# A change to a kernel

A Trainium2 kernel in raw Bass. Each change is traced through the code before it is run; then its result is given, and at the end why.

## The inputs

From the reference program:

~~~python
kernel_name = 'mk_xattn_ffn_d1_seqx_r4_91c804'
~~~

The reference program's inputs, by name, type and shape:

~~~text
x: float32 [4, 1024, 256]
ctx_1024: float32 [4, 77, 256]
mask_SxS2_ik0: int32 [1024, 77]
L0_xattn_Wq: float32 [256, 256]
L0_xattn_bq: float32 [256]
L0_xattn_Wk: float32 [256, 256]
L0_xattn_bk: float32 [256]
L0_xattn_Wv: float32 [256, 256]
L0_xattn_bv: float32 [256]
L0_xattn_Wo: float32 [256, 256]
L0_xattn_bo: float32 [256]
L0_ffn_gate_weight: float32 [32, 256]
L0_ffn_e_score_correction_bias: float32 [32]
L0_ffn_experts_gate_up: float32 [32, 256, 256]
L0_ffn_experts_down: float32 [32, 256, 128]
L0_ffn_shared_gate_w: float32 [256, 256]
L0_ffn_shared_up_w: float32 [256, 256]
L0_ffn_shared_down_w: float32 [256, 256]
~~~

## The kernel

This version passes the check below. Parts that the changes do not touch are left out, as marked.

~~~python
import concourse.bass as bass
from concourse import mybir
from contextlib import ExitStack
import itertools
import numpy as np
B, S, D = 4, 1024, 256
C, H, DH = 77, 16, 16
E, I, TOPK = 32, 128, 6
NG, GS, TOPG = 8, 4, 4
SI = 256
P = 128
KT = D // P
NT = B * S // P
SB = S // P
ROUTE_SCALE = 2.5
EPS = 1e-5
HC = H * C
NCH = -(-HC // P)
PV = DH + 1
HCOLS = 4 * C
MASKED = -float(2 ** 60)
REGION = B * S + P
SHARE = B * S // P
TAKEN, FIRST_TAKEN = -3.0e38, 3.0e38
ROWS = P + E * REGION
NTB = -(-((B * S * TOPK + E * (P - 1)) // P) // 16) * 16
RX = 12
RY = 8
YP = RY // 2
PARTS = (0, 4, 16, NT)
RG = 10
ADD0 = 24
OUT0 = ADD0 + 3
NPR = NTB // 2
UA, UB = 4, 8
WORK = 13056
PACED = NT - 3
OFFS = (2, 4, 6)
LATE = [t for t in range(NT) if t >= NT - B or t % ((NT - B) // B) in OFFS]
EARLY = [t for t in range(NT) if t not in LATE]
NPL = len(LATE) // 2
U0 = NT + 4 - NPL // 2
NX = len(LATE)
def chunk_head(c):
    return min(P * c // C, H - 3)
CONST = {}
def _const_layout():
    at = 0
    for name, n in (("ident", P), ("submask", 2), ("vmask", NCH * 3), ("half_neg", E), ("ones", P),
                    ("iota", E), ("regcol", 2), ("third", 3), ("tri", P), ("rep", HCOLS),
                    ("shares", E), ("step", 2 * NT + 2)):
        CONST[name] = (at, at + n)
        at += n
    return at
NCONST = _const_layout()
NFIRST = CONST["iota"][0]
def constants():
    c = np.zeros((P, NCONST + NTB), np.float32)
    def put(name, a):
        lo, hi = CONST[name]
        c[:, lo:hi] = a
    p = np.arange(P)[:, None]
    put("ident", np.eye(P))
    put("submask", (p % 32) // DH == np.arange(2)[None])
    vm = np.zeros((P, NCH, 3))
    for ch in range(NCH):
        row = ch * P + np.arange(P)
        for j in range(3):
            vm[:, ch, j] = (row // C == chunk_head(ch) + j) & (row < HC)
    put("vmask", vm.reshape(P, -1))
    put("iota", np.arange(E)[None])
    put("regcol", np.concatenate([P + REGION * p, E * (P + REGION * p) + p - (E - 1)], 1))
    c[:, NCONST:] = np.arange(NTB)[None] + 1
    put("third", p == np.arange(3)[None])
    put("half_neg", -0.5)
    put("tri", p < np.arange(P)[None])
    put("ones", 1.0)
    put("rep", p == np.arange(HCOLS)[None] % C)
    put("shares", np.where(p < (REGION - P * SHARE) // SHARE, 2 * SHARE, SHARE) * np.arange(E)[None]
# ... lines 80 to 86 left out
def build(nc, x, mask, wq, wk, wv, wo, bqk, bvo, ctx_t, gate_w, gate_b, egu, edn, sgu, sdn, const_in, ids_in, out):
    fp32, bf16, i32, u32 = mybir.dt.float32, mybir.dt.bfloat16, mybir.dt.int32, mybir.dt.uint32
    ALU, ACT, AX = mybir.AluOpType, mybir.ActivationFunctionType, mybir.AxisListType
    rows = nc.dram_tensor("rows", (ROWS, D), fp32, kind="Internal").ap()
    yrows = nc.dram_tensor("yrows", (NTB * P, D), fp32, kind="Internal").ap()
    tabd = nc.dram_tensor("tabd", (5, E, NT), fp32, kind="Internal").ap()
    with ExitStack() as ctx:
        def sb(name, shape, dt=fp32):
            return ctx.enter_context(nc.sbuf_tensor(name, shape, dt))
        S_ = {}
        def sem(name):
            S_[name] = ctx.enter_context(nc.semaphore(name))
            return S_[name]
# ... lines 100 to 164 left out
        bo_p = wgu[:, S:S + 3 * P]
        x1w = wdn[:, (E - NX) * D:]
        at = 0
        for shape in ([P, 2, D],) * 6 + ([P, 2, NCH * P], [P, NCH, P], [P, 4, D], [P, KT, D], [P, KT, D], [P, KT, E],
# ... lines 169 to 181 left out
        def late_pair(p):
            t0, t1 = LATE[2 * p:2 * p + 2]
            return store.rearrange("p (t d) -> p t d", t=NT)[:, t0:t1 + 1:t1 - t0, :]
        def x1_pair(p):
            t = LATE[2 * p]
            if t >= NT - B:
                return vbf[:, t - (NT - B):t - (NT - B) + 2, 0:D]
            return x1w[:, (B + 2 * p) * D:(B + 2 * p + 2) * D].rearrange("p (b d) -> p b d", b=2)
        def late_ps(p, part):
            return sc_ps[:, 2 * (1 - p % 2) + part, :]
# ... lines 192 to 223 left out
        bank = [ctx.enter_context(nc.psum_tensor(f"bank{i}", [P, 512], fp32)) for i in range(4, 8)]
        sc_ps = ctx.enter_context(nc.psum_tensor("sc_ps", [P, 4, 512], fp32))
# ... lines 226 to 240 left out
        VB = (4, 6, 7, 4, 6)
# ... lines 242 to 260 left out
        def need(eng, name, t, per=1):
            eng.wait_ge(S_[name], (t + 1) * per)
        def freed(eng, name, t, ring, per=1):
            if isinstance(t, int) and t < ring:
                return
            eng.wait_ge(S_[name], (t - (ring - 1)) * per)
        def stored(eng, m, s):
            if s:
                eng.wait_ge(scat[m], s * 16 * TOPK)
# ... lines 270 to 275 left out
        def const(name):
            lo, hi = CONST[name]
            return cst[:, lo:hi]
        block = ctx.enter_context(nc.Block())
        LEAD, LAG = 1, 6
        def over_tiles(step):
            for n in range(-LEAD, NT + LAG):
                def tile(lag, n=n):
                    t = n - lag
                    return (t, t % UA, t // B) if 0 <= t < NT else None
                step(tile, n)
        def at_tile(tile, lag, stage):
            got = tile(lag)
            if got is not None:
                stage(*got)
        def over_pairs(step):
            for n in range(-1, NPR + 2):
                def tile(lag, n=n):
                    i = n - lag
                    return (i, i % UB, i // UB) if 0 <= i < NPR else None
# ... lines 296 to 301 left out
        def stored_before(t):
            return min(NTB, ((t + 1) * P * TOPK + E * (P - 1)) // P)
        @block.sync
        def _(sp):
# ... lines 306 to 311 left out
                             x[:, s * P:(s + 1) * P, :].rearrange("b p d -> p b d")).then_inc(ld_x[s], 16)
                if s == 0:
                    sp.dma_start(cst[:, NFIRST:NCONST], const_in[:, NFIRST:NCONST]).then_inc(S_["ld_mask"], 16)
                    sp.dma_start(maskw[0:C, :], mask).then_inc(S_["ld_mask"], 16)
            sp.dma_start(jrow, const_in[:, NCONST:NCONST + NTB]).then_inc(S_["ld_s"], 16)
            need(sp, "pad_ready", 0)
            sp.dma_start(wsgu[:, :, :], sgu.rearrange("(k p) n -> p k n", p=P)).then_inc(S_["ld_s"], 16)
            sp.dma_start(wsdn[:, :, :], sdn.rearrange("(k p) n -> p k n", p=P)).then_inc(S_["ld_s"], 16)
            def ld_down(e0):
                sp.dma_start(wdn[:, e0 * D:(e0 + 4) * D].rearrange("p (e n) -> p e n", e=4),
                             edn[e0:e0 + 4].rearrange("e p n -> p e n")).then_inc(S_["ld_edn"], 16)
            def ld_experts(t, m, s):
                need(sp, "x1", t)
                if t == 0:
                    need(sp, "wg_free", 0)
                if t < E // 2:
                    e0 = 2 * t
                    sp.dma_start(wgu[:, e0 * 512:(e0 + 2) * 512].rearrange("p (e k n) -> p e k n", e=2, k=KT),
                                 egu[e0:e0 + 2].rearrange("e (k p) n -> p e k n", p=P)).then_inc(S_["ld_egu"], 16)
                elif t < E // 2 + (E - NX) // 4:
                    if t == E // 2:
                        sp.wait_ge(S_["kbd_ready"], 2)
                        need(sp, "vbd_ready", 0, B + NCH)
                        sp.wait_ge(S_["bo_parts"], 9)
                    ld_down(4 * t - 2 * E)
            ahead = rows[0:E * REGION, :].rearrange("(e r) d -> r e d", r=REGION)
            def st_pads(t, m, s):
                if t >= NT - E // 4:
                    e0 = 4 * (t - NT + E // 4)
                    sp.dma_start(ahead[0:P, e0:e0 + 4, :],
                                 padrow[:, :].unsqueeze(1).broadcast_to([P, 4, D])).then_inc(pads_st, 16)
            def step(tile, n):
                at_tile(tile, 0, ld_experts)
                at_tile(tile, 0, st_pads)
            over_tiles(step)
            need(sp, "sbase", len(EARLY) - 1)
            ld_down(E - NX)
            for i in range(1, NX // 4):
                sp.wait_ge(S_["base"], 2 * i)
                ld_down(E - NX + 4 * i)
            need(sp, "tab", 0)
            sp.dma_start(tabd.rearrange("q e t -> e q t"),
                         tab[0:E, NT:6 * NT].rearrange("e (q t) -> e q t", q=5)).then_inc(S_["tab_st"], 16)
            need(sp, "tab_st", 0, 16)
            sp.dma_start(pc[:, :, :], tabd[0:2].rearrange("q e t -> q (e t)").rearrange("q (p c) -> p q c", p=P)
                         ).then_inc(S_["tab_ld"], 16)
            sp.wait_ge(S_["table"], 2)
            sp.wait_ge(pads_st, 16 * E // 4)
            for one in scat:
                sp.wait_ge(one, 16 * TOPK * NT // 4)
            sp.wait_ge(S_["gap"], TOPK * PACED)
            starts = {}
            def ld_tile(j):
                if j % UB == 0:
                    for i, r in enumerate(load_table(mybir.EngineType.SP, 2, j, UB, ROWS - P)):
                        starts[j + i] = r
                if j >= RX:
                    need(sp, "xeT_ps", (j - RX) // 2)
                sp.dma_start(xe[:, j % RX, :], rows[bass.ds(starts.pop(j), P), :]).then_inc(ld_xe[j % RX], 16)
            def st_rows(j):
                need(sp, "ye", j // 2)
                if j >= RY:
                    sp.wait_ge(y_st[j % RY], 16 * (j // RY))
                sp.dma_start(yrows[j * P:(j + 1) * P, :],
                             ye[:, (j // 2) % YP, (j % 2) * D:(j % 2 + 1) * D]).then_inc(y_st[j % RY], 16)
            def st_out(t):
                need(sp, "part", t, TOPK)
                b, s = t % B, t // B
                sp.dma_start(out[b, s * P:(s + 1) * P, :], outb[:, t % 3, :]).then_inc(out_sts[t % 3], 16)
            def ld_bc(q, to):
                sp.dma_start(to.rearrange("p e t -> p (e t)"), tabd[q:q + 1].rearrange("q e t -> q (e t)").broadcast_to([P, E * NT])
                             ).then_inc(S_["bc_ld"], 16)
            for j in range(RX):
                ld_tile(j)
            need(sp, "base", NPL - 1)
            ld_bc(2, bcA)
            ld_bc(4, bcB)
            for n in range(OUT0 + NT * TOPK // 2):
                if n == 3:
                    need(sp, "yaddr", 1)
                    ld_bc(3, bcB)
                if n < NPR:
                    for j in (2 * n, 2 * n + 1):
                        st_rows(j)
                    for j in (2 * n + RX, 2 * n + RX + 1):
                        if j < NTB:
                            ld_tile(j)
                t, part = divmod(n - OUT0, TOPK // 2)
                if part == TOPK // 2 - 1 and t >= 0:
                    st_out(t)
            for i in range(3):
                sp.wait_ge(out_sts[i], 16 * len(range(i, NT, 3)))
        @block.gpsimd
        def _(pool):
            pool.memset(padrow[:, :], 0.0).then_inc(S_["pad_ready"], 1)
            pool.memset(probs[:, :, HC:NCH * P], 0.0).then_inc(S_["probs_zero"], 1)
            pool.memset(selcum[:, :], 0.0).then_inc(S_["selcum"], 1)
            pool.memset(gmax[:, NG:], FIRST_TAKEN).then_inc(S_["top_ends"], 1)
            pool.memset(masked[:, E:], FIRST_TAKEN).then_inc(S_["top_ends"], 1)
            need(pool, "ld_const", 0, 16)
            def inverse_part(i):
                mine = slice(PARTS[i], PARTS[i + 1])
                need(pool, "var1_ready", i)
                pool.tensor_tensor(rstd1[:, mine], tmp1[:, 0, mine], const("half_neg")[:, 0:PARTS[i + 1] - PARTS[i]],
                                   ALU.pow).then_inc(S_["rstd1_ready"], 1)
            inverse_part(0)
            inverse_part(1)
            def late_inverse(t, m, s):
                if t == 1:
                    inverse_part(2)
            gaps = itertools.count()
            def gap(dead):
                done = next(gaps)
                if done:
                    pool.wait_ge(S_["gap"], done)
                pool.memset(dead, 0.0).then_inc(S_["gap"], 1)
# ... lines 428 to 447 left out
            def step(tile, n):
                at_tile(tile, 0, inverse_std(NT - 1, NT))
                at_tile(tile, 3, scatter(0))
                at_tile(tile, 0, inverse_std(NT - 2, NT - 1))
                at_tile(tile, 3, scatter(1))
                at_tile(tile, 0, inverse_std(0, NT - 2))
                at_tile(tile, 0, late_inverse)
            over_tiles(step)
            def gather(t):
                n = stored_before(t)
                need(pool, "dest2", t)
                for k in range(TOPK):
# ... lines 460 to 470 left out
                    pool.indirect_dma_start(yg[:, g % RG, :], None, yrows[0:n * P, :],
                                            bass.IndirectOffsetOnAxis(ap=dest[:, t, k:k + 1], axis=0)
                                            ).then_inc(ld_y[g % RG], 16)
            need(pool, "base", NPL - 1)
            for t in range(NT):
                gather(t)
        @block.scalar
        def _(a):
# ... lines 479 to 488 left out
            def ev_v(pair):
                def stage(t, m, s):
                    if t == 0:
                        need(a, "v_ps", 2 * pair + 1)
                        a.activation(vrows[0:C, 2 * pair:2 * pair + 2, :].rearrange("p b d -> p (b d)"),
                                     bank[2 + pair][0:C, :], ACT.Copy).then_inc(S_["vrows"], 1)
                return stage
# ... lines 496 to 501 left out
            def ev_xT(t, m, s):
                need(a, "xT_ps", t)
                freed(a, "q_ps", t, 2)
                a.activation(xnT[:, m % 2, :].rearrange("p (k n) -> p k n", k=KT), xT_ps, ACT.Copy).then_inc(S_["xnT"], 1)
            def ev_q(t, m, s):
                need(a, "q_ps", t)
                freed(a, "scores", t, 2)
                for h in range(2):
                    last = a.activation(qT[:, m % 2, h * P:(h + 1) * P], q_ps[:, h * P:(h + 1) * P], ACT.Identity,
                                        bias=bias_qk[:, h:h + 1])
                last.then_inc(S_["qT"], 1)
            def exps(t, m, s):
                need(a, "score_sub", t)
                a.activation(probs[:, m % 2, 0:HC], probs[:, m % 2, 0:HC], ACT.Exp,
                             scale=float(DH) ** -0.5).then_inc(S_["probs"], 1)
            def ev_pT(f):
                def stage(t, m, s):
                    need(a, f"pT_ps{f}", t)
                    if t >= 1:
                        a.wait_ge(S_["pv"], 3 * (t - 1) + f + 1)
                    n = min(4, NCH - 4 * f)
                    a.activation(pTf[:, 4 * f * P:(4 * f + n) * P], pT_ps[f][:, 0:n * P], ACT.Copy).then_inc(S_[f"pT{f}"], 1)
                return stage
            def ev_oT(t, m, s):
                need(a, "oT_ps", t)
                freed(a, "y_ps", t, 2)
                a.activation(oT[:, m % 2, :], oT_ps, ACT.Copy).then_inc(S_["oT"], 1)
            def ev_x2T(t, m, s):
                need(a, "x2T_ps", t)
                a.activation(store[:, t * D:(t + 1) * D].rearrange("p (k n) -> p k n", k=KT), x2T_ps,
                             ACT.Copy).then_inc(S_["xn2T"], 1)
            def half_tanh(t, m, s):
                if t in EARLY:
                    need(a, "up_ps", EARLY.index(t))
                    a.activation(store[:, t * D:(t + 1) * D], gate_ps, ACT.Tanh, scale=0.5).then_inc(S_["th"], 1)
            def gate_exp(t, m, s):
                need(a, "logits", t)
                freed(a, "gate_add", t, 2)
                a.activation(gexp[:, m % 2, :], lg_ps, ACT.Exp, scale=-1.0).then_inc(S_["gate_exp"], 1)
            def late_tanh(p):
                need(a, "lup_ps", p)
                a.activation(late_pair(p), late_ps(p, 0).rearrange("p (b d) -> p b d", b=2), ACT.Tanh, scale=0.5).then_inc(S_["lth"], 1)
            def late_even(n):
                if U0 <= n < U0 + NPL // 2:
                    late_tanh(2 * (n - U0))
            def late_odd(n):
                if U0 < n <= U0 + NPL // 2:
                    late_tanh(2 * (n - U0) - 1)
            def step(tile, n):
                at_tile(tile, 2, ev_pT(1))
                at_tile(tile, 1, exps)
                at_tile(tile, 0, ev_q)
                at_tile(tile, 4, ev_x2T)
                at_tile(tile, 5, half_tanh)
                late_odd(n)
                at_tile(tile, -1, norm1)
                at_tile(tile, 1, ev_pT(2))
                at_tile(tile, 4, gate_exp)
                at_tile(tile, -1, ev_xT)
                at_tile(tile, -1, ev_v(0))
                at_tile(tile, -1, ev_v(1))
                at_tile(tile, 2, ev_oT)
                at_tile(tile, 1, ev_pT(0))
                late_even(n)
            over_tiles(step)
            for one in scat:
                a.wait_ge(one, 16 * TOPK * NT // 4)
            a.wait_ge(S_["ld_egu"], 16 * (E // 2))
            a.wait_ge(S_["table"], 2)
            def ev_xeT(i, m, q):
                need(a, "xeT_ps", i)
                freed(a, "gu_ps", i, 2)
                a.activation(xeT[:, m % 2, :], ps8[m % 2], ACT.Copy).then_inc(S_["xeT"], 1)
            def silu(i, m, q):
                need(a, "gu_ps", i)
                freed(a, "hid", i, 2)
                a.activation(act[:, m % 2, :].rearrange("p (w n) -> p w n", w=2),
                             ps8[2 + m % 2].rearrange("p (w n) -> p w n", w=2)[:, :, 0:I], ACT.Silu).then_inc(S_["act"], 1)
            named = {}
            def lay_weights(i, m, q):
                if m == 0:
                    for w, e in enumerate(load_table(mybir.EngineType.Activation, 0, 2 * i, 2 * UB, E - 1)):
                        if w % 2 == 1:
                            named[2 * i + w] = e
                freed(a, "gu_ps", i, 2)
                if i == 0:
                    need(a, "base", NPL - 1)
                a.activation(wst[1][m % 2], wgu[:, bass.ds(named.pop(2 * i + 1) * 512, 512)], ACT.Copy).then_inc(S_["laid1"], 1)
            def ev_ye(i, m, q):
                need(a, "ye_ps", i)
                if i == 0:
                    need(a, "base", NPL - 1)
                if i >= YP:
                    for w in range(2):
                        a.wait_ge(y_st[(2 * i + w) % RY], 16 * ((2 * i + w) // RY))
                a.activation(ye[:, i % YP, :], ps8[6 + m % 2], ACT.Copy).then_inc(S_["ye"], 1)
            def pstep(tile, n):
                at_tile(tile, -1, ev_xeT)
                at_tile(tile, -1, lay_weights)
                at_tile(tile, 0, silu)
                at_tile(tile, 1, ev_ye)
            over_pairs(pstep)
        @block.tensor
        def _(pe):
# ... lines 606 to 623 left out
            def v_last(t, m, s):
                if t == 0:
                    v_row(3)
            def v_chunks(c0, c1):
                def stage(t, m, s):
                    if t:
                        return
                    if c0 == 0:
                        need(pe, "vrows", 0, 2)
                    for c in range(c0, c1):
                        off, n0 = c * P % C, chunk_head(c) * DH
                        if c >= 6:
                            pe.wait_ge(S_["vbd_ready"], B + c // 2 * 2 - 4)
                        mm(vchunk[c].rearrange("p (b n) -> p b n", b=B), const("rep")[0:C, off:off + P],
                           vrows[0:C, :, n0:n0 + 3 * DH], start=True, stop=True).then_inc(S_["vchunk_ps"], 1)
                return stage
# ... lines 640 to 679 left out
            def tr_p(f):
                def stage(t, m, s):
                    if f == 0:
                        read_out(pe, "o", t, -1)
                    if f == 1:
                        read_out(pe, "gate_exp", t, -3)
                        if 1 <= t <= 2:
                            read_out(pe, "pT1", t, -1)
                    if f == 2:
                        need(pe, "probs", t)
                        if t == 0:
                            need(pe, "probs_zero", 0)
                            pe.wait_ge(S_["vbd_ready"], B + NCH)
                        read_out(pe, "x1", t, -2)
                        if 1 <= t <= 1:
                            read_out(pe, "pT2", t, -1)
                    for c in range(4 * f, min(4 * f + 4, NCH)):
                        last = nc.tensor.transpose(pT_ps[f][:, (c % 4) * P:(c % 4 + 1) * P],
                                                   probs[:, m % 2, c * P:(c + 1) * P], ident)
                    last.then_inc(S_[f"pT_ps{f}"], 1)
                return stage
            def pv(f):
                def stage(t, m, s):
                    need(pe, f"pT{f}", t)
                    if f == 0:
                        read_out(pe, "pT0", t, 0)
                    for c in range(4 * f, min(4 * f + 4, NCH)):
                        n0 = chunk_head(c) * PV
                        last = mm(pv_ps[:, n0:n0 + 3 * PV], pT[:, c, :], vbd[:, m, c, :, :].rearrange("p a b -> p (a b)"),
                                  start=c == 0, stop=c == NCH - 1, skip_group_check=True)
                    last.then_inc(S_["pv"], 1)
                return stage
# ... lines 712 to 764 left out
                last.then_inc(S_["up_ps"], 1)
            def dn(t, m, s):
                if t not in EARLY:
                    return
                need(pe, "hidt", EARLY.index(t), 2)
                need(pe, "score_sub0", t + 5)
                for k in range(KT):
                    last = mm(dn_ps, store[:, t * D + k * P:t * D + (k + 1) * P], wsdn[:, k, :], start=k == 0,
                              stop=k == KT - 1)
                last.then_inc(S_["dn_ps"], 1)
            def late_up(p):
                xs = late_pair(p).rearrange("p b (k n) -> p b k n", k=KT)
                if p == 0:
                    need(pe, "score_sub", NT - 1)
                elif p == 1:
                    need(pe, "hidt", len(EARLY) - 1, 2)
                    need(pe, "sbase", len(EARLY) - 1)
                else:
                    need(pe, "lhid", p - 2, 2)
                for part in (1, 0):
                    if part == 0 and p >= 2:
                        need(pe, "base", p - 2)
                    for h in range(2):
                        for k in range(KT):
                            last = mm(late_ps(p, part).rearrange("p (b h n) -> p b h n", b=2, h=KT)[:, :, h, :],
                                      wsgu[:, k, part * SI + h * P:part * SI + (h + 1) * P],
                                      xs[:, :, k, :], start=k == 0, stop=k == KT - 1)
                last.then_inc(S_["lup_ps"], 1)
            def late_down(p):
                need(pe, "lhid", p, 2)
                for b in range(2):
                    t = LATE[2 * p + b]
                    for k in range(KT):
                        last = mm(late_ps(p, 0)[:, b * D:(b + 1) * D],
                                  store[:, t * D + k * P:t * D + (k + 1) * P], wsdn[:, k, :],
                                  start=k == 0, stop=k == KT - 1)
                last.then_inc(S_["ldn"], 1)
            def late_a(n):
                if U0 <= n < U0 + NPL // 2:
                    late_up(2 * (n - U0))
            def late_b(n):
                if U0 < n < U0 + NPL // 2:
                    late_down(2 * (n - U0) - 1)
            def late_c(n):
                if U0 <= n < U0 + NPL // 2:
                    late_up(2 * (n - U0) + 1)
                    late_down(2 * (n - U0))
            def count_chosen(t0, t1):
                for t in range(t0, t1):
                    last = mm(cum_ps, sel[:, t, :], stepb[:, NT - t:2 * NT + 1 - t], start=t == 0, stop=t == NT - 1)
                if t1 == NT:
                    last.then_inc(S_["cum_ps"], 1)
            def count_early(t, m, s):
                if t == NT - 1:
                    count_chosen(0, NT - 2)
            def count_last(t, m, s):
                if t == NT - 1:
                    count_chosen(NT - 2, NT)
            def step(tile, n):
                at_tile(tile, 4, gate)
                at_tile(tile, 0, qk)
                at_tile(tile, -1, tr_x)
                at_tile(tile, -1, v_last)
                at_tile(tile, 0, v_chunks(0, 6))
                at_tile(tile, 2, tr_o)
                at_tile(tile, 1, tr_p(0))
                at_tile(tile, 1, tr_p(1))
                at_tile(tile, -1, q_proj)
                late_a(n)
                at_tile(tile, 2, o_proj)
                at_tile(tile, 3, tr_x2)
                at_tile(tile, 0, v_chunks(6, NCH))
                at_tile(tile, 4, up)
                at_tile(tile, 5, dn)
                at_tile(tile, 4, count_early)
                at_tile(tile, 1, pv(0))
                at_tile(tile, 1, pv(1))
                at_tile(tile, 1, pv(2))
                late_b(n)
                at_tile(tile, 4, rank)
                at_tile(tile, 4, count_last)
                late_c(n)
                at_tile(tile, 0, tr_p(2))
            over_tiles(step)
            def number_blocks():
                need(pe, "fresh", 0)
                mm(pos_ps, const("tri")[0:E, 0:E], fresh[0:E, :], start=True, stop=False)
                mm(pos_ps, const("ones")[0:E, 0:E], begun[0:E, 0:NT], start=False,
                   stop=True).then_inc(S_["pos_ps"], 1)
            def lay_table():
                for c in range(E * NT // P):
                    need(pe, "named", c)
                    last = mm(sch_ps, const("ones")[:, 0:1], oh[:, c, :], start=c == 0, stop=c == E * NT // P - 1)
                last.then_inc(S_["sch_ps"], 1)
            number_blocks()
            late_down(NPL - 1)
            lay_table()
            pe.wait_ge(S_["table"], 2)
            need(pe, "base", NPL - 1)
            def tr_xe(i, m, q):
                for w in range(2):
                    j = 2 * i + w
                    pe.wait_ge(ld_xe[j % RX], (j // RX + 1) * 16)
                    for k in range(KT):
                        last = nc.tensor.transpose(ps8[m % 2][:, (2 * w + k) * P:(2 * w + k + 1) * P],
                                                   xe[:, j % RX, k * P:(k + 1) * P], ident)
                last.then_inc(S_["xeT_ps"], 1)
            expert = {}
            def gate_up(i, m, q):
                if m == 0:
                    for w, e in enumerate(load_table(mybir.EngineType.PE, 0, 2 * i, 2 * UB, E - 1)):
                        expert[2 * i + w] = e
                need(pe, "xeT", i)
                freed(pe, "hid", i, 2)
                for w in range(2):
                    need(pe, f"laid{w}", i)
                    for g in range(2):
                        for k in range(KT):
                            last = mm(ps8[2 + m % 2][:, (2 * w + g) * P:(2 * w + g + 1) * P],
                                      wst[w][m % 2][:, k * 2 * I + g * I:k * 2 * I + (g + 1) * I],
                                      xeT[:, m % 2, (2 * w + k) * P:(2 * w + k + 1) * P], start=k == 0, stop=k == KT - 1)
                last.then_inc(S_["gu_ps"], 1)
            def down(i, m, q):
                need(pe, "hid", i)
                freed(pe, "ye", i, 2)
                if i == 0:
                    pe.wait_ge(S_["ld_edn"], 16 * (E // 4))
                for w in range(2):
                    e = expert.pop(2 * i + w)
                    last = mm(ps8[6 + m % 2][:, w * D:(w + 1) * D], hid[:, m % 2, w * P:(w + 1) * P],
                              wdn[:, bass.ds(e * D, D)], start=True, stop=True)
                last.then_inc(S_["ye_ps"], 1)
            def pstep(tile, n):
                at_tile(tile, -1, tr_xe)
                at_tile(tile, 0, gate_up)
                at_tile(tile, 1, down)
            over_pairs(pstep)
        @block.vector
        def _(v):
# ... lines 904 to 1002 left out
            def four(half):
                return sc_ps[:, 2 * half:2 * half + 2, 0:HCOLS].rearrange("p r (h c) -> p r h c", h=4)
            def row_max(half):
                def stage(t, m, s):
                    need(v, "scores", t)
                    red(mx4[:, 2 * half:2 * half + 2, :], four(half), AX.X, ALU.max).then_inc(S_[f"score_max{half}"], 1)
                return stage
            def shift(half):
                def stage(t, m, s):
                    need(v, f"score_max{half}", t)
                    if half == 0:
                        freed(v, "pT_ps1", t, 2)
                    last = tt(probs[:, m % 2, 0:HC].rearrange("p (r h c) -> p r h c", r=4, h=4)[:, 2 * half:2 * half + 2],
                              four(half), mx4[:, 2 * half:2 * half + 2, :].unsqueeze(3).broadcast_to([P, 2, 4, C]),
                              ALU.subtract)
                    last.then_inc(S_[("score_sub0", "score_sub")[half]], 1)
                return stage
            pvv = pv_ps.rearrange("p (h n) -> p h n", h=H)
            def inverse_sums(t, m, s):
                need(v, "pv", t, 3)
                v.reciprocal(rsum[:, :], pvv[:, :, DH]).then_inc(S_["o_rcp"], 1)
# ... lines 1024 to 1033 left out
            def x1_stats(t, m, s):
                need(v, "x1", t)
                v.bn_stats(stats2[:, :], x1_at(t)).then_inc(S_["stats2"], 1)
            def x1_mean_var(t, m, s):
                need(v, "stats2", t)
                v.bn_aggr(mv2[:, m % 2, :], stats2[:, :]).then_inc(S_["mv2"], 1)
# ... lines 1040 to 1049 left out
            def gate_add(t, m, s):
                need(v, "gate_exp", t)
                ts(gsum[:, :], gexp[:, m % 2, :], 1.0, None, ALU.add).then_inc(S_["gate_add"], 1)
            def sigmoid(t, m, s):
                need(v, "gate_add", t)
                v.reciprocal(score[:, m % 2, :], gsum[:, :]).then_inc(S_["score"], 1)
            def corrected(t, m, s):
                need(v, "score", t)
                tt(sfc[:, :], score[:, m % 2, :], gbias[:, :], ALU.add).then_inc(S_["sfc"], 1)
            def group_max(t, m, s):
                need(v, "sfc", t)
                red(gmax[:, 0:NG], sfc[:, :].rearrange("p (g n) -> p g n", g=NG), AX.X, ALU.max).then_inc(S_["group"], 1)
            def group_top(t, m, s):
                v.wait_ge(S_["group"], 3 * t + 1)
                v.max(gtop[:, :], gmax[:, :]).then_inc(S_["group"], 1)
            def group_take(t, m, s):
                v.wait_ge(S_["group"], 3 * t + 2)
                v.match_replace(gleft[:, :], gtop[:, :], gmax[:, :], TAKEN).then_inc(S_["group"], 1)
# ... lines 1068 to 1073 left out
            def expert_top(t, m, s):
                v.wait_ge(S_["expert"], 3 * t + 1)
                v.max(etop[:, :], masked[:, :]).then_inc(S_["expert"], 1)
            def expert_take(t, m, s):
                v.wait_ge(S_["expert"], 3 * t + 2)
                v.match_replace(eleft[:, :], etop[:, :], masked[:, :], TAKEN).then_inc(S_["expert"], 1)
            def expert_select(t, m, s):
                v.wait_ge(S_["expert"], 3 * t + 3)
                ts(sel[:, t, :], eleft[:, 0:E], TAKEN, None, ALU.is_equal).then_inc(S_["sel"], 1)
            def chosen_scores(t, m, s):
                v.wait_ge(S_["expert"], 3 * t + 3)
                v.scalar_tensor_tensor(wsel[:, t, :], eleft[:, 0:E], TAKEN, score[:, m % 2, :], ALU.is_equal, ALU.mult)
            def gated(i):
                def stage(t, m, s):
                    if t not in EARLY:
                        return
                    mine = store[:, t * D:(t + 1) * D]
                    if i == 0:
                        need(v, "th", EARLY.index(t))
                        v.scalar_tensor_tensor(mine, mine, 1.0, gate_ps, ALU.add, ALU.mult).then_inc(S_["hidt"], 1)
                    else:
                        v.wait_ge(S_["hidt"], 2 * EARLY.index(t) + 1)
                        v.scalar_tensor_tensor(mine, mine, 0.5, up_ps, ALU.mult, ALU.mult).then_inc(S_["hidt"], 1)
                return stage
            def add_shared(t, m, s):
                if t in EARLY:
                    need(v, "dn_ps", EARLY.index(t))
                    tt(store[:, t * D:(t + 1) * D], dn_ps, x1_at(t), ALU.add).then_inc(S_["sbase"], 1)
            def place_chosen(t, m, s):
                need(v, "rank", t)
                tt(place[:, :, t], rk_ps, sel[:, t, :], ALU.mult).then_inc(S_["place"], 1)
            def count_on(t, m, s):
                need(v, "rank", t)
                tt(selcum[:, :], selcum[:, :], sel[:, t, :], ALU.add).then_inc(S_["selcum"], 1)
            def place_index(t, m, s):
                need(v, "place", t)
                v.max(dest[:, t, :], place[:, :, t]).then_inc(S_["dest"], 1)
            def late_hidden(p):
                need(v, "lth", p)
                v.scalar_tensor_tensor(late_pair(p), late_pair(p), 1.0, late_ps(p, 0).rearrange("p (b d) -> p b d", b=2), ALU.add, ALU.mult).then_inc(S_["lhid"], 1)
                v.wait_ge(S_["lhid"], 2 * p + 1)
                v.scalar_tensor_tensor(late_pair(p), late_pair(p), 0.5, late_ps(p, 1).rearrange("p (b d) -> p b d", b=2), ALU.mult, ALU.mult).then_inc(S_["lhid"], 1)
            def late_base(p):
                need(v, "ldn", p)
                tt(late_pair(p), late_ps(p, 0).rearrange("p (b d) -> p b d", b=2), x1_pair(p), ALU.add).then_inc(S_["base"], 1)
            def late_middle(n):
                if U0 < n < U0 + NPL // 2:
                    late_base(2 * (n - U0 - 1))
                    late_hidden(2 * (n - U0) - 1)
            def late_end(n):
                if U0 < n < U0 + NPL // 2:
                    late_base(2 * (n - U0) - 1)
                if U0 <= n < U0 + NPL // 2:
                    late_hidden(2 * (n - U0))
            def step(tile, n):
                at_tile(tile, 5, expert_take)
                at_tile(tile, 6, count_on)
                at_tile(tile, 1, row_max(1))
                at_tile(tile, 1, shift(1))
                at_tile(tile, 1, late_values)
                at_tile(tile, 1, late_bias)
                at_tile(tile, 1, late_stats)
                at_tile(tile, 5, expert_select)
                at_tile(tile, 3, residual)
                at_tile(tile, 3, x1_stats)
                at_tile(tile, 5, chosen_scores)
                at_tile(tile, 5, gated(0))
                at_tile(tile, 6, add_shared)
                at_tile(tile, 5, gated(1))
                at_tile(tile, 5, place_chosen)
                at_tile(tile, 2, inverse_sums)
                at_tile(tile, 2, normalise)
                at_tile(tile, 3, x1_mean_var)
                at_tile(tile, 4, gate_add)
                at_tile(tile, 3, x1_var_eps)
                at_tile(tile, 5, place_index)
                late_middle(n)
                at_tile(tile, 4, sigmoid)
                at_tile(tile, 3, norm2)
                at_tile(tile, 4, corrected)
                at_tile(tile, 0, row_max(0))
                at_tile(tile, 4, group_max)
                at_tile(tile, 0, shift(0))
                at_tile(tile, 4, group_top)
                at_tile(tile, 4, group_take)
                at_tile(tile, 4, mask_groups)
                at_tile(tile, 4, expert_top)
                late_end(n)
            over_tiles(step)
            v.memset(tab[0:E, 0:NT], 0.0).then_inc(S_["sch"], 1)
            v.memset(run[0:E, :, 0:NT], 0.0).then_inc(S_["sch"], 1)
            pos1, row, code, a_old, a_new = (tab[0:E, (1 + i) * NT:(2 + i) * NT] for i in range(5))
            back, lack, differ = moved[0:E, 0:NT + 1], moved[0:E, NT + 1:NT + 2], moved[0:E, NT + 2:2 * NT + 2]
            total = begun[0:E, NT:NT + 1]
            begun_int = begun_i[0:E, :].bitcast(i32)
            def begin_blocks():
                need(v, "cum_ps", 0)
                ts(begun_int, cum_ps, float(P - 1), None, ALU.add).then_inc(S_["sch"], 1)
                v.wait_ge(S_["sch"], 3)
                ts(begun_int, begun_int, 7, None, ALU.logical_shift_right).then_inc(S_["sch"], 1)
                v.wait_ge(S_["sch"], 4)
                v.tensor_copy(begun[0:E, :], begun_int).then_inc(S_["sch"], 1)
                v.wait_ge(S_["sch"], 5)
                v.scalar_tensor_tensor(lack, total, float(P), cum_ps[:, NT:NT + 1], ALU.mult,
                                       ALU.subtract).then_inc(S_["sch"], 1)
                tt(fresh[0:E, :], begun[0:E, 1:NT + 1], begun[0:E, 0:NT], ALU.subtract).then_inc(S_["fresh"], 1)
                ts(thr[0:E, :], begun[0:E, 0:NT], float(P), const("regcol")[0:E, 0:1], ALU.mult,
                   ALU.add).then_inc(S_["sch"], 1)
                ts(code, begun[0:E, 0:NT], float(P * E), const("regcol")[0:E, 1:2], ALU.mult,
                   ALU.add).then_inc(S_["sch"], 1)
                v.wait_ge(S_["sch"], 8)
                ts(back, begun[0:E, :], total, lack, ALU.is_equal, ALU.mult).then_inc(S_["sch"], 1)
                v.wait_ge(S_["sch"], 9)
                v.scalar_tensor_tensor(row, back[:, 1:NT + 1], -float(E), code, ALU.mult, ALU.add).then_inc(S_["sch"], 1)
                tt(thr[0:E, :], thr[0:E, :], back[:, 0:NT], ALU.subtract).then_inc(S_["sch"], 1)
                v.scalar_tensor_tensor(differ, back[:, 1:NT + 1], -float(P), back[:, 0:NT], ALU.add,
                                       ALU.subtract).then_inc(S_["sch"], 1)
            def follow_blocks():
                need(v, "pos_ps", 0)
                v.scalar_tensor_tensor(pos1, pos_ps, 1.0, fresh[0:E, :], ALU.add, ALU.mult).then_inc(S_["sch"], 1)
                before = tab[0:E, 0:2 * NT]
                for i in range(5):
                    v.wait_ge(S_["sch"], i + 13)
                    after = run[0:E, i % 2, :]
                    tt(after[:, NT:2 * NT], before[:, NT:2 * NT], before[:, NT - 2 ** i:2 * NT - 2 ** i],
                       ALU.max).then_inc(S_["sch"], 1)
                    before = after
                last = before[:, NT - 1:2 * NT - 1]
                v.wait_ge(S_["sch"], 18)
                v.scalar_tensor_tensor(a_old, last, float(P), thr[0:E, :], ALU.mult, ALU.subtract).then_inc(S_["sch"], 1)
                tt(apart[0:E, :], pos1, last, ALU.subtract).then_inc(S_["sch"], 1)
                v.wait_ge(S_["sch"], 20)
                v.scalar_tensor_tensor(a_new, apart[0:E, :], float(P), differ, ALU.mult, ALU.add).then_inc(S_["tab"], 1)
            def name_blocks():
                need(v, "tab_ld", 0, 16)
                v.wait_ge(S_["ld_s"], 48)
                for c in range(E * NT // P):
                    ts(oh[:, c, :], jrow, pc[:, 0, c:c + 1], pc[:, 1, c:c + 1], ALU.is_equal,
                       ALU.mult).then_inc(S_["named"], 1)
            def read_table():
                need(v, "sch_ps", 0)
                ts(codes[:, 0:NTB], sch_ps, float(E - 1), None, ALU.add).then_inc(S_["sch"], 1)
                v.wait_ge(S_["sch"], 21)
                ts(table[:, 0:NTB], codes[:, 0:NTB], E - 1, None, ALU.bitwise_and).then_inc(S_["table"], 1)
                ts(table[:, 2 * P:2 * P + NTB], codes[:, 0:NTB], 5, None, ALU.logical_shift_right).then_inc(S_["table"], 1)
            def address_rows(i):
                if i == 0:
                    v.wait_ge(S_["bc_ld"], 32)
                    v.scalar_tensor_tensor(bcA, place[:, :, :], float(E), bcA, ALU.mult, ALU.is_ge).then_inc(S_["yaddr"], 1)
                    return
                need(v, "yaddr", i - 1)
                if i == 1:
                    tt(bcA, bcA, bcB, ALU.mult).then_inc(S_["yaddr"], 1)
                if i == 2:
                    v.wait_ge(S_["bc_ld"], 48)
                    tt(bcA, bcA, bcB, ALU.add).then_inc(S_["yaddr"], 1)
                if i == 3:
                    tt(bcA, bcA, place[:, :, :], ALU.add).then_inc(S_["yaddr"], 1)
                if i == 4:
                    v.scalar_tensor_tensor(place[:, :, :], place[:, :, :], 0.0, bcA, ALU.is_gt,
                                           ALU.mult).then_inc(S_["yaddr"], 1)
            def address_slots(t0, t1):
                if t0 == 0:
                    need(v, "yaddr", 0, 5)
                    for one in scat:
                        v.wait_ge(one, 16 * TOPK * NT // 4)
                for t in range(t0, t1):
                    v.max(dest[:, t, :], place[:, :, t]).then_inc(S_["dest2"], 1)
            begin_blocks()
            late_base(NPL - 2)
            late_hidden(NPL - 1)
            follow_blocks()
            late_base(NPL - 1)
            red(wnorm[:, 0, :], wsel[:, :, :], AX.X, ALU.add).then_inc(S_["wnorm"], 1)
            v.wait_ge(S_["wnorm"], 1)
            ts(wnorm[:, 1, :], wnorm[:, 0, :], 1e-20, None, ALU.add).then_inc(S_["wnorm"], 1)
            v.wait_ge(S_["wnorm"], 2)
            v.reciprocal(wnorm[:, 2, :], wnorm[:, 1, :]).then_inc(S_["wnorm"], 1)
            v.wait_ge(S_["wnorm"], 3)
            ts(wnorm[:, 0, :], wnorm[:, 2, :], ROUTE_SCALE, None, ALU.mult).then_inc(S_["wnorm"], 1)
            v.wait_ge(S_["wnorm"], 4)
            name_blocks()
            read_table()
            v.wait_ge(S_["table"], 2)
            v.wait_ge(S_["ld_egu"], 16 * (E // 2))
            def hidden(i, m, q):
                need(v, "act", i)
                freed(v, "ye_ps", i, 2)
                tt(hid[:, m % 2, :].rearrange("p (w n) -> p w n", w=2), act[:, m % 2, :].rearrange("p (w n) -> p w n", w=2),
                   ps8[2 + m % 2].rearrange("p (w n) -> p w n", w=2)[:, :, I:2 * I], ALU.mult).then_inc(S_["hid"], 1)
            def slot_weights(t):
                freed(v, "slotw", t, 1, 3)
                tt(eqk[:, :, :], place[:, :, t].unsqueeze(1).broadcast_to([P, TOPK, E]),
                   dest[:, t, 0:TOPK].unsqueeze(2).broadcast_to([P, TOPK, E]), ALU.is_equal).then_inc(S_["slotw"], 1)
                v.wait_ge(S_["slotw"], 3 * t + 1)
                v.scalar_tensor_tensor(eqk[:, :, :], eqk[:, :, :], wnorm[:, 0, t:t + 1],
                                       wsel[:, t, :].unsqueeze(1).broadcast_to([P, TOPK, E]), ALU.mult,
                                       ALU.mult).then_inc(S_["slotw"], 1)
                v.wait_ge(S_["slotw"], 3 * t + 2)
                if t >= 2:
                    need(v, "part", t - 2, TOPK)
                red(slotw[:, t % 2, 0:TOPK], eqk[:, :, :], AX.X, ALU.add).then_inc(S_["slotw"], 1)
            def add_rows(t, k):
                g = t * TOPK + k
                if k == 0:
                    v.wait_ge(S_["slotw"], 3 * t + 3)
                    if t >= 3:
                        v.wait_ge(out_sts[t % 3], 16 * (t // 3))
                else:
                    v.wait_ge(S_["part"], g)
                v.wait_ge(ld_y[g % RG], 16 * (g // RG + 1))
                so_far = store[:, t * D:(t + 1) * D] if k == 0 else outb[:, t % 3, :]
                v.scalar_tensor_tensor(outb[:, t % 3, :], yg[:, g % RG, :], slotw[:, t % 2, k:k + 1], so_far, ALU.mult,
                                       ALU.add).then_inc(S_["part"], 1)
            def combine(n):
                for g in (2 * (n - ADD0), 2 * (n - ADD0) + 1):
                    t, k = divmod(g, TOPK)
                    if 0 <= t < NT:
                        if k == 0:
                            slot_weights(t)
# ... lines 1294 to 1302 left out
            ADDRESS = (1, 2, 6, 7, 8)
# ... lines 1304 to 1318 left out
def kernel(x, ctx_1024, mask_SxS2_ik0, L0_xattn_Wq, L0_xattn_bq, L0_xattn_Wk, L0_xattn_bk, L0_xattn_Wv, L0_xattn_bv,
# ... lines 1320 to 1341 left out
    aps = [nc.dram_tensor(n, a.shape, mybir.dt.from_np(a.dtype), kind="ExternalInput").ap() for n, a in arrays.items()]
    out = nc.dram_tensor("out", (B, S, D), mybir.dt.float32, kind="ExternalOutput").ap()
# ... lines 1344 to 1346 left out
~~~

## The check

Each version is built for the chip and then run in the instruction-level simulator with its race detector on. The run must end, and the outputs must be finite and agree with the reference within bounds. A version can fail by a data race, a semaphore race, a deadlock, NaN or inf, wrong values, a read of memory that it has not written, or a refusal by the build. The simulator fills memory that was never written with NaN and refuses most reads of bytes that still belong to an earlier tile. The race detector takes semaphore waits and drains, with what follows from them, as order. Queue order serves between TensorE's matmuls and transposes, except in the row-tile case below; on another engine it does not order a compute instruction's write after an earlier compute instruction's read, whatever the distance. It also counts as data races, when nothing orders them, two engines on one PSUM bank and 32-partition quadrant, reads included; two matmuls from different row tiles of one tiling mode into one bank and quadrant; and two Pool instructions in which different Q7 cores both read or both write the same 16 partitions, the cores being counted from each operand's start partition. A wait on an engine's compute instruction covers its earlier compute instructions. Most reads of SBUF or PSUM bytes last written under another tensor's name are refused, padding included.

## Change 1, to the kernel above

~~~diff
--- before.py
+++ after.py
@@ -39,7 +39,8 @@
 LATE = [t for t in range(NT) if t >= NT - B or t % ((NT - B) // B) in OFFS]
 EARLY = [t for t in range(NT) if t not in LATE]
 NPL = len(LATE) // 2
-U0 = NT + 4 - NPL // 2
+LOOPED = 4
+U0 = NT + 4 - LOOPED
 NX = len(LATE)
 def chunk_head(c):
     return min(P * c // C, H - 3)
@@ -541,19 +542,16 @@
             def late_tanh(p):
                 need(a, "lup_ps", p)
                 a.activation(late_pair(p), late_ps(p, 0).rearrange("p (b d) -> p b d", b=2), ACT.Tanh, scale=0.5).then_inc(S_["lth"], 1)
-            def late_even(n):
-                if U0 <= n < U0 + NPL // 2:
-                    late_tanh(2 * (n - U0))
-            def late_odd(n):
-                if U0 < n <= U0 + NPL // 2:
-                    late_tanh(2 * (n - U0) - 1)
+            def late_act(n):
+                if U0 < n <= U0 + LOOPED:
+                    late_tanh(n - 1 - U0)
             def step(tile, n):
                 at_tile(tile, 2, ev_pT(1))
                 at_tile(tile, 1, exps)
                 at_tile(tile, 0, ev_q)
                 at_tile(tile, 4, ev_x2T)
                 at_tile(tile, 5, half_tanh)
-                late_odd(n)
+                late_act(n)
                 at_tile(tile, -1, norm1)
                 at_tile(tile, 1, ev_pT(2))
                 at_tile(tile, 4, gate_exp)
@@ -562,8 +560,9 @@
                 at_tile(tile, -1, ev_v(1))
                 at_tile(tile, 2, ev_oT)
                 at_tile(tile, 1, ev_pT(0))
-                late_even(n)
             over_tiles(step)
+            for p in range(LOOPED, NPL):
+                late_tanh(p)
             for one in scat:
                 a.wait_ge(one, 16 * TOPK * NT // 4)
             a.wait_ge(S_["ld_egu"], 16 * (E // 2))
@@ -799,16 +798,12 @@
                                   store[:, t * D + k * P:t * D + (k + 1) * P], wsdn[:, k, :],
                                   start=k == 0, stop=k == KT - 1)
                 last.then_inc(S_["ldn"], 1)
-            def late_a(n):
-                if U0 <= n < U0 + NPL // 2:
-                    late_up(2 * (n - U0))
-            def late_b(n):
-                if U0 < n < U0 + NPL // 2:
-                    late_down(2 * (n - U0) - 1)
-            def late_c(n):
-                if U0 <= n < U0 + NPL // 2:
-                    late_up(2 * (n - U0) + 1)
-                    late_down(2 * (n - U0))
+            def late_pe(n):
+                p = n - U0
+                if 0 <= p < LOOPED:
+                    late_up(p)
+                    if p:
+                        late_down(p - 1)
             def count_chosen(t0, t1):
                 for t in range(t0, t1):
                     last = mm(cum_ps, sel[:, t, :], stepb[:, NT - t:2 * NT + 1 - t], start=t == 0, stop=t == NT - 1)
@@ -830,7 +825,6 @@
                 at_tile(tile, 1, tr_p(0))
                 at_tile(tile, 1, tr_p(1))
                 at_tile(tile, -1, q_proj)
-                late_a(n)
                 at_tile(tile, 2, o_proj)
                 at_tile(tile, 3, tr_x2)
                 at_tile(tile, 0, v_chunks(6, NCH))
@@ -840,10 +834,9 @@
                 at_tile(tile, 1, pv(0))
                 at_tile(tile, 1, pv(1))
                 at_tile(tile, 1, pv(2))
-                late_b(n)
                 at_tile(tile, 4, rank)
                 at_tile(tile, 4, count_last)
-                late_c(n)
+                late_pe(n)
                 at_tile(tile, 0, tr_p(2))
             over_tiles(step)
             def number_blocks():
@@ -856,9 +849,14 @@
                     need(pe, "named", c)
                     last = mm(sch_ps, const("ones")[:, 0:1], oh[:, c, :], start=c == 0, stop=c == E * NT // P - 1)
                 last.then_inc(S_["sch_ps"], 1)
-            number_blocks()
-            late_down(NPL - 1)
-            lay_table()
+            for p in range(LOOPED, NPL + 1):
+                if p == LOOPED + 1:
+                    number_blocks()
+                if p == NPL - 1:
+                    lay_table()
+                if p < NPL:
+                    late_up(p)
+                late_down(p - 1)
             pe.wait_ge(S_["table"], 2)
             need(pe, "base", NPL - 1)
             def tr_xe(i, m, q):
@@ -1116,24 +1114,21 @@
             def late_base(p):
                 need(v, "ldn", p)
                 tt(late_pair(p), late_ps(p, 0).rearrange("p (b d) -> p b d", b=2), x1_pair(p), ALU.add).then_inc(S_["base"], 1)
-            def late_middle(n):
-                if U0 < n < U0 + NPL // 2:
-                    late_base(2 * (n - U0 - 1))
-                    late_hidden(2 * (n - U0) - 1)
-            def late_end(n):
-                if U0 < n < U0 + NPL // 2:
-                    late_base(2 * (n - U0) - 1)
-                if U0 <= n < U0 + NPL // 2:
-                    late_hidden(2 * (n - U0))
+            def late_dve(n):
+                p = n - 1 - U0
+                if 0 <= p < LOOPED - 1:
+                    if p:
+                        late_base(p - 1)
+                    late_hidden(p)
             def step(tile, n):
                 at_tile(tile, 5, expert_take)
                 at_tile(tile, 6, count_on)
+                at_tile(tile, 5, expert_select)
                 at_tile(tile, 1, row_max(1))
                 at_tile(tile, 1, shift(1))
                 at_tile(tile, 1, late_values)
                 at_tile(tile, 1, late_bias)
                 at_tile(tile, 1, late_stats)
-                at_tile(tile, 5, expert_select)
                 at_tile(tile, 3, residual)
                 at_tile(tile, 3, x1_stats)
                 at_tile(tile, 5, chosen_scores)
@@ -1147,7 +1142,7 @@
                 at_tile(tile, 4, gate_add)
                 at_tile(tile, 3, x1_var_eps)
                 at_tile(tile, 5, place_index)
-                late_middle(n)
+                late_dve(n)
                 at_tile(tile, 4, sigmoid)
                 at_tile(tile, 3, norm2)
                 at_tile(tile, 4, corrected)
@@ -1158,7 +1153,6 @@
                 at_tile(tile, 4, group_take)
                 at_tile(tile, 4, mask_groups)
                 at_tile(tile, 4, expert_top)
-                late_end(n)
             over_tiles(step)
             v.memset(tab[0:E, 0:NT], 0.0).then_inc(S_["sch"], 1)
             v.memset(run[0:E, :, 0:NT], 0.0).then_inc(S_["sch"], 1)
@@ -1240,9 +1234,18 @@
                 for t in range(t0, t1):
                     v.max(dest[:, t, :], place[:, :, t]).then_inc(S_["dest2"], 1)
             begin_blocks()
+            late_base(LOOPED - 2)
+            late_hidden(LOOPED - 1)
+            follow_blocks()
+            for p in range(LOOPED, NPL - 2):
+                late_base(p - 1)
+                late_hidden(p)
+            name_blocks()
+            late_base(NPL - 3)
+            late_hidden(NPL - 2)
+            read_table()
             late_base(NPL - 2)
             late_hidden(NPL - 1)
-            follow_blocks()
             late_base(NPL - 1)
             red(wnorm[:, 0, :], wsel[:, :, :], AX.X, ALU.add).then_inc(S_["wnorm"], 1)
             v.wait_ge(S_["wnorm"], 1)
@@ -1252,8 +1255,6 @@
             v.wait_ge(S_["wnorm"], 3)
             ts(wnorm[:, 0, :], wnorm[:, 2, :], ROUTE_SCALE, None, ALU.mult).then_inc(S_["wnorm"], 1)
             v.wait_ge(S_["wnorm"], 4)
-            name_blocks()
-            read_table()
             v.wait_ge(S_["table"], 2)
             v.wait_ge(S_["ld_egu"], 16 * (E // 2))
             def hidden(i, m, q):
~~~

### Trace

1. Hunks in diff order.
 - Constants: `LOOPED = 4`, `U0 = NT + 4 - LOOPED`.
 - ScalarE: `late_act` replaces `late_even`/`late_odd`, and tanh of pairs LOOPED.. follows the loop (`lup_ps`, `lth`, `sc_ps`).
 - TensorE: `late_pe` replaces `late_a`/`late_b`/`late_c`. After the loop, ups and downs are mixed with `number_blocks` and `lay_table` (`lhid`, `base`, `ldn`, `fresh`, `named`).
 - VectorE: `late_dve` replaces `late_middle`/`late_end`, and `expert_select` moves ahead of `row_max(1)`.
 - VectorE tail: late stages are spread among `follow_blocks`, `name_blocks` and `read_table`.
 - The SP and Pool blocks are untouched.

2. Numbers. NT = 32, and (NT-B)//B = 7. LATE holds 2,4,6,9,11,13,16,18,20,23,25,27 and 28..31, which is 16 tiles, so NPL = 8, NX = 16 and len(EARLY) = 16. U0 was 36-4 = 32 and is still 32. `over_tiles` runs n = -1..37.

3. Pair coverage.
 - TensorE: n=32 up0; n=33 up1, down0; n=34 up2, down1; n=35 up3, down2. After the loop: up4, down3; `number_blocks`, up5, down4; up6, down5; `lay_table`, up7, down6; down7. Each pair occurs once.
 - ScalarE: tanh0..3 at n=33..36, then 4..7.
 - VectorE: n=33 hidden0; n=34 base0, hidden1; n=35 base1, hidden2. In the tail: base2, hidden3; base3, hidden4; base4, hidden5; base5, hidden6; base6, hidden7; base7. This is complete as well.

4. PSUM reuse within `sc_ps`. Pair p uses banks 2(1-p%2) and the next, so up2 rewrites pair 0's banks 2 and 3. `need(pe, "lhid", p - 2, 2)` gives lhid >= 2, which covers both VectorE reads of pair 0, and through `lth` the tanh read. Part 0 also waits for `base` >= 1, covering base0's read of bank 2. A middle case, up5: lhid >= 8 and base >= 4 cover hidden3 and base3. The last, up7: lhid >= 12 and base >= 6. Down p waits for lhid >= 2(p+1) before it overwrites part 0. This order rests on completion semaphores attached to the engine instructions, as the Trainium skill's PSUM page requires, and it holds.

5. First writes of those banks. up0 waits for score_sub >= 32, the last `shift(1)`, and VectorE's earlier `shift(0)` of tile 31 is covered too. up1 adds hidt >= 32 and sbase >= 16, both met by n=32. Neither wait lost its producer.

6. Is the moved `expert_select` still ordered? It waits for `expert` >= 3t+3, which `expert_take`, two instructions ahead, provides. `count_on` still precedes it, so a wait on `sel` still covers the `selcum` update. The next `expert_take` waits on a later VectorE increment that follows `chosen_scores`, so the write of `eleft` is ordered after both reads. What `rank` formerly gained from `sel` standing after `row_max(1)` and `shift(1)` lies in unprinted lines of `rank` and `read_out`; no claim is made there.

7. Can the loop stall? `rank` of tile 31 (TensorE n=35) needs `expert_select` of 31 (VectorE n=36), so VectorE must finish n=35: base1 needs ldn >= 2 from down1 (TensorE n=34), and hidden2 needs lth >= 3, hence up2 (TensorE n=34). Both are issued before that `rank`. At n=34, base0 and hidden1 need down0 and up1, from n=33. At n=33, hidden0 needs up0, from n=32. No cycle arises in the loop.

8. The tail up to `follow_blocks`. `begin_blocks` needs `cum_ps`, from n=35 ahead of up3. base2 needs down2 (n=35), and hidden3 needs tanh3 (ScalarE n=36) from up3. TensorE's up4 needs lhid >= 6 and base >= 3, and down3 needs lhid >= 8; all of these come before `follow_blocks`. Then `number_blocks` needs `fresh`, from `begin_blocks`. `pos_ps` is therefore produced and `follow_blocks` ends with the `tab` increment. The bank of `pos_ps` is in unprinted lines and is not guessed.

9. The next VectorE work is `for p in range(LOOPED, NPL - 2)`, p = 4 and 5: base3, hidden4, base4, hidden5. Their inputs are down3, up4, down4 and up5, with up5 needing base >= 4 (base3) and lhid >= 8. These all proceed. The semaphore `base` now stands at 5, for base0..base4.

10. `name_blocks` then opens with `need(v, "tab_ld", 0, 16)`. Who supplies `tab_ld`, and what stands ahead of it? SP issues that DMA in its own in-order stream, after:
 `for i in range(1, NX // 4): sp.wait_ge(S_["base"], 2 * i)`
 NX // 4 = 4, so i = 1, 2, 3 and the waits are base >= 2, 4 and 6. Only then come `need(sp, "tab", 0)`, the `tabd` store and the `pc` load that increments `tab_ld`.

11. Can base reach 6 before `name_blocks` passes? The sixth increment belongs to base5, written as `late_base(NPL - 3)`, and that line stands after `name_blocks()` in the VectorE stream. VectorE waits for `tab_ld` >= 16, SP waits for base >= 6, and neither can move. Might another increment lift `base`? The printed increment is in `late_base` alone, and `need(pe, "base", p - 2)` with `need(..., NPL - 1)` counts one per pair, so an extra one would spoil the bank protection in step 4. In the earlier version base6 preceded `follow_blocks` and base7 preceded `name_blocks`, so base was 8 when `tab_ld` was needed and SP's wait had already cleared.

12. Does anything else release the pair? TensorE can issue up6 (base >= 5, lhid >= 10) and down5 (lhid >= 12), then stops in `lay_table` on `named`, which `name_blocks` alone supplies. ScalarE can finish tanh6, then waits for up7, which sits behind `lay_table`. Pool's final gathers need base >= 8. None of these raises `base` or `tab_ld`. The stall does not depend on timing, since both waits are static positions in in-order streams.

13. Weighing. The slot and bank protection checked in steps 4 and 5 stands. The unseen bank placements of `pos_ps` and `sch_ps` leave only a possible PSUM conflict, whereas the cycle between SP's `base` >= 6 and VectorE's `tab_ld` >= 16 is met on every schedule. The forecast is that the run never ends: a deadlock.

Verdict before the run: it deadlocks (chance of passing: 2 in 100).

### Result

The version deadlocked.

~~~text
DeadlockException: Deadlock detected!
simulate(): machine quiescent with 41 timeline(s) still parked — deadlock:
  Core 0: DVE waits for SP, SP waits for DVE.
  Core 0: DVE is stuck at I-17736 (EventSemaphore, just before kernel.py:1205): tab_ld (Sem177) is 0 and must be >= 1
~~~

## Trying a fix

Steps 10 and 11 found it: VectorE stops on `tab_ld` at 0 inside `name_blocks`, while SP's third wait needs `base` >= 6 and only five increments precede `name_blocks()`. The repair must put `late_base(NPL - 3)` ahead of it, since SP's load overwrites the x1 data which that stage reads.

~~~diff
--- before.py
+++ after.py
@@ -1241,6 +1241,6 @@
                 late_base(p - 1)
                 late_hidden(p)
+            late_base(NPL - 3)
             name_blocks()
-            late_base(NPL - 3)
             late_hidden(NPL - 2)
             read_table()
~~~

Base5 needs `ldn` >= 6. TensorE issues up6 and down5 before `lay_table`, with `base` >= 5 and `lhid` >= 12 already supplied. SP then passes its sixth count and loads `pc`; hidden6, up7 and down6 follow without a cycle. Later counts stay the same. The remaining risk is that `oh` or `sch_ps` likely shares memory or a bank with late-pair data, because `name_blocks` formerly followed base7; those placements are not printed. Chance of passing: 72 in 100.

The patched version passed the check.

The run confirms that the moved call breaks the cycle and that the guessed clash of `oh` or `sch_ps` raised no fault; the patched version was not run on a chip. It is a cure: SP's wait keeps its count. It gives up base5 behind the table load. "The repair must put `late_base(NPL - 3)` ahead" is false: SP's last `base` wait and load, moved behind the `pc` load, would also break the cycle.

## Why change 1 failed

The rule comes from the code: an in-order queue cannot meet a wait with an increment that it reaches only after that wait, even when the dependence runs through another queue. Before the change, all eight `late_base` calls preceded `name_blocks()`, which protected these lines. A chip would hang too (not run): the Trainium skill's page on debugging hangs lists unsatisfiable semaphore waits as a cause.

The trace in hindsight. The forecast of a deadlock was right, and steps 9 to 11 decided it. Steps 6, 8 and 13 left `rank`, `read_out` and the banks of `pos_ps` and `sch_ps` open because those lines are left out. The patched version keeps the new `expert_select` position and TensorE order, and the check raised no fault there. The runs showed no second fault.

To carry over. When work that raises a semaphore is moved behind a wait, on a DMA or on another engine, list every wait that the supplying queue meets before the instruction that meets it, and count how many increments the waiting queue has made by then.
